# Reordering the prologue for block 0 on ScalarE, VectorE and TensorE: context splits, x normalisation and transposes, and the Wq split

A Trainium2 kernel in raw Bass, reviewed for correctness before it was run.

## The reference

~~~python
import numpy as np
import jax
import jax.numpy as jnp
def _softmax(x, axis=-1):
    return jax.nn.softmax(x, axis=axis)
def _gelu(x):
    return jax.nn.gelu(x, approximate=True)
def _silu(x):
    return jax.nn.silu(x)
def _sigmoid(x):
    return jax.nn.sigmoid(x)
def _layernorm(x, axis=-1, eps=1e-05):
    m = jnp.mean(x, axis=axis, keepdims=True)
    v = jnp.var(x, axis=axis, keepdims=True)
    return (x - m) / jnp.sqrt(v + eps)
def _scatter_add(tgt, idx, src, axis=0):
    return tgt.at[idx].add(src)
def _segment_sum(src, seg, n):
    return jax.ops.segment_sum(src, seg, n)
kernel_name = 'mk_flamingo_gated_d1_seqx_r4_cf50c5'
def setup_inputs(seed: int=0):
    np.random.seed(seed)
    _w = jnp.asarray
    def _rec_inputs():
        import jax
        import jax.numpy as jnp
        _rk = jax.random.key(seed)
        x = 7.22e-05 + 1 * jax.random.normal(jax.random.fold_in(_rk, 1), (8, 256, 512), jnp.float32)
        _lenS = 256 - jax.random.randint(jax.random.fold_in(_rk, 7), (8,), 0, max(1, 256 // 4) + 1, jnp.int32)
        _lenS2 = 256 - jax.random.randint(jax.random.fold_in(_rk, 8), (8,), 0, max(1, 256 // 4) + 1, jnp.int32)
        _ctx_2048P = jax.random.normal(jax.random.fold_in(_rk, 11), (8, 16, 512), jnp.float32)
        _ctx_2048c = jax.random.dirichlet(jax.random.fold_in(_rk, 511), 0.3 * jnp.ones((16,), jnp.float32), (8, 256))
        _ctx_2048t = jnp.einsum('bsk,bkd->bsd', _ctx_2048c, _ctx_2048P)
        _ctx_2048t = _ctx_2048t * jax.lax.rsqrt(jnp.mean(jnp.square(_ctx_2048t)) + 1e-12) * 0.953939
        ctx_2048 = 4.13588e-05 + 0.999923 * (_ctx_2048t + 0.3 * jax.random.normal(jax.random.fold_in(_rk, 611), (8, 256, 512), jnp.float32))
        _g = jax.random.normal(jax.random.fold_in(_rk, 9001), (2, 1), jnp.float32)
        _g = jnp.sign(_g) * jnp.maximum(jnp.abs(_g), 1.0) + (_g == 0) * 1.0
        g_xattn = _g[0]
        g_ffn = _g[1]
        return (x, ctx_2048, g_xattn, g_ffn)
    x, ctx_2048, g_xattn, g_ffn = _rec_inputs()
    def _L0_xattn_setup():
        import jax, jax.numpy as jnp
        import numpy as np
        import math
        EMBED = 512
        HEADS = 32
        GROUPS = 8
        GROUP_HEADS = HEADS // GROUPS
        HEAD_DIM = EMBED // HEADS
        B, S = (4, 256)
        key = jax.random.key(seed)
        ks = jax.random.split(key, 8)
        sc = 0.02
        return {'q': jax.random.normal(ks[0], (B, S, EMBED), jnp.float32), 'k': jax.random.normal(ks[1], (B, S, EMBED), jnp.float32), 'v': jax.random.normal(ks[2], (B, S, EMBED), jnp.float32), 'Wq': jax.random.normal(ks[3], (EMBED, EMBED), jnp.float32) * sc, 'Wk': jax.random.normal(ks[4], (GROUPS * HEAD_DIM, EMBED), jnp.float32) * sc, 'Wv': jax.random.normal(ks[5], (GROUPS * HEAD_DIM, EMBED), jnp.float32) * sc, 'Wfc': jax.random.normal(ks[6], (EMBED, EMBED), jnp.float32) * sc, 'bfc': jnp.zeros((EMBED,), jnp.float32)}
    _L0_xattn_all = _L0_xattn_setup()
    _L0_xattn_in = {k: v for k, v in _L0_xattn_all.items() if k in ('Wq', 'Wk', 'Wv', 'Wfc', 'bfc')}
    del _L0_xattn_all
    def _L0_ffn_setup():
        import jax, jax.numpy as jnp
        import numpy as np
        HIDDEN = 512
        INTER = 2048
        MOE_INTER = 256
        N_ROUTED = 8
        NUM_LOCAL = 8
        TOP_K = 2
        B, S = (4, 512)
        def _mlp(x, gw, uw, dw):
            g = x @ gw.T
            u = x @ uw.T
            return g * jax.nn.sigmoid(g) * u @ dw.T
        key = jax.random.key(seed)
        ks = jax.random.split(key, 8)
        std = 0.02
        return {'hidden_states': jax.random.normal(ks[0], (B, S, HIDDEN), jnp.float32), 'router_weight': jax.random.normal(ks[1], (N_ROUTED, HIDDEN), jnp.float32) * std, 'sh_gate': jax.random.normal(ks[2], (INTER, HIDDEN), jnp.float32) * std, 'sh_up': jax.random.normal(ks[3], (INTER, HIDDEN), jnp.float32) * std, 'sh_down': jax.random.normal(ks[4], (HIDDEN, INTER), jnp.float32) * std, 'r_gate': jax.random.normal(ks[5], (MOE_INTER, HIDDEN), jnp.float32) * std, 'r_up': jax.random.normal(ks[6], (MOE_INTER, HIDDEN), jnp.float32) * std, 'r_down': jax.random.normal(ks[7], (HIDDEN, MOE_INTER), jnp.float32) * std}
    _L0_ffn_all = _L0_ffn_setup()
    _L0_ffn_in = {k: v for k, v in _L0_ffn_all.items() if k in ('router_weight', 'sh_gate', 'sh_up', 'sh_down', 'r_gate', 'r_up', 'r_down')}
    del _L0_ffn_all
    return {'x': x, 'ctx_2048': ctx_2048, 'g_xattn': g_xattn, 'g_ffn': g_ffn, 'L0_xattn_Wq': _L0_xattn_in['Wq'], 'L0_xattn_Wk': _L0_xattn_in['Wk'], 'L0_xattn_Wv': _L0_xattn_in['Wv'], 'L0_xattn_Wfc': _L0_xattn_in['Wfc'], 'L0_xattn_bfc': _L0_xattn_in['bfc'], 'L0_ffn_router_weight': _L0_ffn_in['router_weight'], 'L0_ffn_sh_gate': _L0_ffn_in['sh_gate'], 'L0_ffn_sh_up': _L0_ffn_in['sh_up'], 'L0_ffn_sh_down': _L0_ffn_in['sh_down'], 'L0_ffn_r_gate': _L0_ffn_in['r_gate'], 'L0_ffn_r_up': _L0_ffn_in['r_up'], 'L0_ffn_r_down': _L0_ffn_in['r_down']}
def reference(x, ctx_2048, g_xattn, g_ffn, L0_xattn_Wq, L0_xattn_Wk, L0_xattn_Wv, L0_xattn_Wfc, L0_xattn_bfc, L0_ffn_router_weight, L0_ffn_sh_gate, L0_ffn_sh_up, L0_ffn_sh_down, L0_ffn_r_gate, L0_ffn_r_up, L0_ffn_r_down):
    import jax
    import jax.numpy as jnp
    def _L0_xattn_ref(q, k, v, Wq, Wk, Wv, Wfc, bfc):
        import jax, jax.numpy as jnp
        import numpy as np
        import math
        EMBED = 512
        HEADS = 32
        GROUPS = 8
        GROUP_HEADS = HEADS // GROUPS
        HEAD_DIM = EMBED // HEADS
        B, S = (4, 256)
        N, S_, _ = q.shape
        qh = (q @ Wq.T).reshape(N, S_, HEADS, HEAD_DIM).transpose(0, 2, 1, 3)
        kh = (k @ Wk.T).reshape(N, S_, GROUPS, HEAD_DIM).transpose(0, 2, 1, 3)
        vh = (v @ Wv.T).reshape(N, S_, GROUPS, HEAD_DIM).transpose(0, 2, 1, 3)
        kh = jnp.repeat(kh, GROUP_HEADS, axis=1)
        vh = jnp.repeat(vh, GROUP_HEADS, axis=1)
        score = jnp.einsum('bhqd,bhkd->bhqk', qh, kh) / math.sqrt(HEAD_DIM)
        attn = jax.nn.softmax(score, axis=-1)
        out = jnp.einsum('bhqk,bhkd->bhqd', attn, vh)
        out = out.transpose(0, 2, 1, 3).reshape(N, S_, EMBED)
        return out @ Wfc.T + bfc
    def _L0_ffn_ref(hidden_states, router_weight, sh_gate, sh_up, sh_down, r_gate, r_up, r_down):
        import jax, jax.numpy as jnp
        import numpy as np
        HIDDEN = 512
        INTER = 2048
        MOE_INTER = 256
        N_ROUTED = 8
        NUM_LOCAL = 8
        TOP_K = 2
        B, S = (4, 512)
        def _mlp(x, gw, uw, dw):
            g = x @ gw.T
            u = x @ uw.T
            return g * jax.nn.sigmoid(g) * u @ dw.T
        Bsz, Seq, H = hidden_states.shape
        x = hidden_states.reshape(-1, H)
        logits = x.astype(jnp.float32) @ router_weight.astype(jnp.float32).T
        topk_vals, topk_idx = jax.lax.top_k(logits, TOP_K)
        topk_w = jax.nn.softmax(topk_vals, axis=-1)
        slot_mask = (topk_idx < NUM_LOCAL).astype(topk_w.dtype)
        comb_w = jnp.sum(topk_w * slot_mask, axis=-1).astype(x.dtype)
        shared = _mlp(x, sh_gate, sh_up, sh_down)
        routed = _mlp(x, r_gate, r_up, r_down) * comb_w[:, None]
        return (shared + routed).reshape(Bsz, Seq, H)
    x = x + jnp.tanh(g_xattn[0]) * _L0_xattn_ref(_layernorm(x, axis=-1), ctx_2048, ctx_2048, L0_xattn_Wq, L0_xattn_Wk, L0_xattn_Wv, L0_xattn_Wfc, L0_xattn_bfc)
    x = x + jnp.tanh(g_ffn[0]) * _L0_ffn_ref(_layernorm(x, axis=-1), L0_ffn_router_weight, L0_ffn_sh_gate, L0_ffn_sh_up, L0_ffn_sh_down, L0_ffn_r_gate, L0_ffn_r_up, L0_ffn_r_down)
    return x
_drawn_inputs = setup_inputs
def setup_inputs(seed=0):
    import zlib
    import numpy as np
    out = dict(_drawn_inputs(seed))
    spreads = {'L0_xattn_bfc': (0.0, 0.1)}
    factors = {'L0_xattn_Wq': 8.0, 'L0_xattn_Wk': 8.0, 'L0_ffn_router_weight': 8.0}
    for name, (base, spread) in spreads.items():
        noise = np.random.default_rng([zlib.crc32(name.encode()), seed]).standard_normal(out[name].shape)
        drawn = base * np.exp(spread * noise) if base else spread * noise
        out[name] = jnp.asarray(drawn.astype(out[name].dtype))
    for name, factor in factors.items():
        out[name] = (out[name] * factor).astype(out[name].dtype)
    return out
~~~

## The kernel before

This version passed the check below.

Parts that the change does not touch are left out, as marked.

~~~python
import numpy as np
import concourse.bass as bass
from concourse import mybir
from contextlib import ExitStack
B, S, D = 8, 256, 512
HEADS, GROUPS, DH = 32, 8, 16
SHARED, ROUTED, EXPERTS = 2048, 256, 8
P = 128
T = B * S
DC = D // P
BLOCK = 2 * S
BLOCKS = T // BLOCK
TILES = BLOCK // P
HC = P // DH
CHUNKS = HEADS // HC
STEPS = 2 * CHUNKS
RH = HEADS // GROUPS
KV = GROUPS * DH
UNITS = 8
CONSTS = 2
SM = P // 2 + 1
MROW = SM
ST = MROW + 1
VW = 32
SC = 256
SECTIONS = (SHARED + ROUTED) // SC
IC = SC // P
GUW = DC * SC
SECW = 2 * GUW + IC * D
EPS = 1e-5
def build(nc, x, ctxT, wq, wk, wv, wfc, bfc, g_x, g_f, w_ffn, w_r, out):
    f32, f32r = mybir.dt.float32, mybir.dt.float32r
    ALU, ACT, AX = mybir.AluOpType, mybir.ActivationFunctionType, mybir.AxisListType
    q_scr = nc.dram_tensor("q_scr", (2, BLOCKS, CHUNKS, P, BLOCK), f32, kind="Internal").ap()
    k_scr = nc.dram_tensor("k_scr", (2, BLOCKS, P, BLOCK), f32, kind="Internal").ap()
    with ExitStack() as ctx:
        def sem(name):
            return ctx.enter_context(nc.semaphore(name))
        def sb(name, shape, dt=f32, where=ctx):
            return where.enter_context(nc.sbuf_tensor(name, shape, dt))
# ... lines 41 to 109 left out
        bank = [ctx.enter_context(nc.psum_tensor(f"bank{i}", [P, 512], f32)) for i in range(8)]
        STB, OTB, TPB, PJ = bank[2:4], bank[4], bank[5], bank[6:8]
# ... lines 112 to 142 left out
        LOTS = (0, TILES, (BLOCKS - 1) * TILES, BLOCKS * TILES)
# ... lines 144 to 292 left out
        def _(pool):
            g = nc.gpsimd
            def cx_low(tb, c):
                pool.wait_ge(cx_hi, DC * tb + c + 1)
                g.tensor_tensor(cx_l[:, c % 2, :], cx_raw[:, c % 2, :], cx_h[:, c % 2, :].bitcast(f32),
# ... lines 298 to 323 left out
            def body(t, first, last):
                for s in range(STEPS):
# ... lines 326 to 328 left out
                    if s in (1, 3):
                        cx_low(t + 1, s - 1)
                        cx_low(t + 1, s)
                    if first and s == 4:
                        deviations(2)
# ... lines 334 to 341 left out
                    pool.wait_ge(f_add, TILES * BLOCKS)
                    pool.wait_ge(a_lo, STEPS * BLOCKS)
                if not isinstance(sc, int) or sc >= 2:
                    pool.wait_ge(y_full, TILES * BLOCKS * (sc - 1))
                pool.sem_inc(pool_waits)
                g.tensor_copy(w_h[par][:, :], w_raw[:, par, :]).then_inc(ffn_w_hi, 1)
                pool.wait_ge(ffn_w_hi, sc + 1)
                g.tensor_tensor(w_l[par][:, :], w_raw[:, par, :], w_h[par][:, :].bitcast(f32),
                                ALU.subtract).then_inc(ffn_w_ok, 1)
            blocks(pool, body)
            split_w(0, 0)
            for lot, (a, b) in enumerate(((0, 12), (12, 16))):
                pool.wait_ge(ln2_var, b)
                root(1, a, b)
                pool.wait_ge(var_ok, lot + len(LOTS))
                g.tensor_tensor(rstd[:, 1, a:b], rstd[:, 1, a:b], power[:, 0:b - a], ALU.pow).then_inc(rs2_ok, 1)
            split_w(1, 1)
            with pool.Fori(0, (SECTIONS - 3) // 2) as i:
                split_w(2 * i + 2, 0)
                split_w(2 * i + 3, 1)
            split_w(SECTIONS - 1, 0)
        @block.scalar
        def _(act):
            def copy(out, in_):
                return nc.scalar.activation(out, in_, ACT.Copy)
            def normalise(lot, i, slot):
                tile = xa[:, bass.ds(i, 1), :].rearrange("p a d -> p (a d)")
                return nc.scalar.activation(xn[:, slot, :], tile, ACT.Identity,
                                            bias=nmr[:, lot, bass.ds(i, 1)], scale=rstd[:, lot, bass.ds(i, 1)])
            def xn_tile(tb, j):
                if not (isinstance(tb, int) and tb == 0):
                    act.wait_ge(x_tr, TILES * (tb - 1) + j + 1)
                if j == 0:
                    act.wait_ge(nm_ok, tb + 1 if isinstance(tb, int) and tb < 2 else len(LOTS) - 1)
                normalise(0, TILES * tb + j, j).then_inc(xn_ok, 1)
            def cx_high(tb, c):
                act.wait_ge(in_cx[c % 2], 16 * (2 * tb + c // 2 + 1))
                if not (isinstance(tb, int) and tb == 0 and c < 2):
                    act.wait_ge(cx_used, DC * tb + c - 1)
                copy(cx_h[:, c % 2, :], cx_raw[:, c % 2, :]).then_inc(cx_hi, 1)
            def x_high(tb, j):
                act.wait_ge(x_tr, TILES * tb + j + 1)
                if not (isinstance(tb, int) and tb == 0):
                    act.wait_ge(q_pr, CHUNKS * tb)
                copy(xnT_h[:, :, j * P:(j + 1) * P],
                     x_bank(tb, j)[:, :].rearrange("p (c q) -> p c q", c=DC)).then_inc(x_hi, 1)
            def q_high(tb, oc):
                act.wait_ge(q_pr, CHUNKS * tb + oc + 1)
                if isinstance(tb, int) and tb == 0:
                    if oc >= 2:
                        act.wait_ge(q_wr[oc - 2], 32)
                else:
                    act.wait_ge(q_wr[(oc + 2) % 4], 32 * (tb + 1) if oc >= 2 else 32 * tb)
                copy(qx_h[:, oc % 2, :], PJ[(oc + 1) % 2][:, :]).then_inc(q_hi, 1)
            def k_high(tb):
                act.wait_ge(k_pr, tb + 1)
                if not (isinstance(tb, int) and tb == 0):
                    act.wait_ge(k_wr, 32 * tb)
                copy(kx_h[:, :], PJ[0][:, :]).then_inc(k_hi, 1)
            def v_copy(tb):
                act.wait_ge(cx_used, DC * (tb + 1))
                if not (isinstance(tb, int) and tb == 0):
                    act.wait_ge(vt_tr, 2 * tb)
                copy(vT[:, :], PJ[1][:, :]).then_inc(v_cp, 1)
            def vt_copy(tb, bb):
                act.wait_ge(vt_tr, 2 * tb + bb + 1)
                if not (isinstance(tb, int) and tb == 0):
                    act.wait_ge(pv_ok, 4 * (STEPS * (tb - 1) + CHUNKS * (bb + 1)))
                copy(vals[:, bb, :, :, 0:DH],
                     PJ[(bb + 1) % 2][:, 0:S].rearrange("p (k g d) -> p k g d", k=S // P, g=GROUPS)).then_inc(vt_cp, 1)
            def m_copy(n):
                act.wait_ge(mt_tr, n + 1)
                if not (isinstance(n, int) and n == 0):
                    act.wait_ge(m_rd, 32 * n)
                nc.scalar.activation(mT[:, :], TPB[0:16, 0:P], ACT.Copy, scale=-1.0).then_inc(mt_cp, 1)
            def wq_high(half):
                act.wait_ge(in_wq, 16)
                w = slice(half * DC * D // 2, (half + 1) * DC * D // 2)
                copy(wq_h[:, :, :].rearrange("p c n -> p (c n)")[:, w], wq_raw[:, w]).then_inc(w_hi, 1)
            act.wait_ge(in_wkv, 32)
            copy(wkv_h[:, :, :, :].rearrange("p a c n -> p (a c n)"), wkv_raw).then_inc(w_hi, 1)
            cx_high(0, 0)
            cx_high(0, 1)
            xn_tile(0, 0)
            xn_tile(0, 1)
            wq_high(0)
            cx_high(0, 2)
            xn_tile(0, 2)
            cx_high(0, 3)
            xn_tile(0, 3)
            x_high(0, 0)
            x_high(0, 1)
            wq_high(1)
            x_high(0, 2)
            x_high(0, 3)
            k_high(0)
            v_copy(0)
            act.wait_ge(in_vectors, 64)
            nc.scalar.activation(tgx[:, :], gates[:, 0:1], ACT.Tanh).then_inc(gate_ok, 1)
            nc.scalar.activation(tgf[:, :], gates[:, 1:2], ACT.Tanh).then_inc(gate_ok, 1)
            q_high(0, 0)
            q_high(0, 1)
            q_high(0, 2)
            m_copy(0)
            vt_copy(0, 0)
            act.wait_ge(in_wfc, 16)
            copy(wfc_h[:, :, :].rearrange("p c n -> p (c n)"), wfc_raw[:, :]).then_inc(w_hi, 1)
            q_high(0, 3)
            act.wait_ge(wq_ok, 2)
            act.wait_ge(wkv_ok, 1)
            def a_high(n, c, batch):
                act.wait_ge(at_ok, n + 1)
                last_batch = isinstance(batch, int) and batch == B - 1
                if isinstance(n, int) and n == 0:
                    act.wait_ge(wfc_ok, 1)
                if last_batch:
                    for oc in (2, 3):
                        act.wait_ge(q_wr[oc], 32 * BLOCKS)
                elif not (isinstance(batch, int) and batch == 0):
                    act.wait_ge(f_mm, 2 * batch)
                copy(a_split(True, last_batch)[:, c, :], aT[:, :]).then_inc(a_hi, 1)
            def x2_tile(i):
                if i == 0 or i == 12:
                    act.wait_ge(nm2_ok, 1 if i == 0 else 2)
                if i < TILES:
                    act.wait_ge(x_tr, T // P - TILES + i + 1)
                else:
                    act.wait_ge(x2_tr, i - TILES + 1)
                normalise(1, i, i % 4).then_inc(xn2_ok, 1)
            def body(t, first, last):
                nx = t + 1
                for s in range(STEPS):
                    n = STEPS * t + s
                    for u in range(UNITS):
                        p = u // 2
                        act.wait_ge(st_full, UNITS * n + u + 1)
                        if u % 2 == 0 and not (first and s == 0):
                            act.wait_ge(pv_ok, 4 * (n - 1) + p + 1)
                        nc.scalar.activation(probs[:, p, 2 * (u % 2):2 * (u % 2) + 2, :],
                                             STB[u % 2][:, :].rearrange("p (r q) -> p r q", r=2),
                                             ACT.Exp, scale=float(DH) ** -0.5).then_inc(exp_ok, 1)
                        if s == 0 and u == 2 and not last:
                            x_high(nx, 0)
                        if u == 2 and (not last or s + 1 < STEPS):
                            m_copy(n + 1)
                        if u == split_unit(s) and not (first and s == 0):
                            a_high(n - 1, (s - 1) % CHUNKS, 2 * t + (s - 1) // CHUNKS)
                        if s == 2 and u == 2:
                            vt_copy(t, 1)
                        if last and (s, u) in ((6, 3), (6, 7), (7, 3), (7, 7)):
                            x2_tile(2 * (s - 6) + u // 7)
                        if last:
                            continue
                        if s == 0 and u < 2:
                            xn_tile(nx, u)
                        if s == 0 and u == 5:
                            x_high(nx, 1)
                        if s == 1 and u in (1, 3):
                            xn_tile(nx, 2 + u // 2)
                        if s == 1 and u in (2, 6):
                            cx_high(nx, u // 4)
                        if s == 1 and u in (5, 7):
                            x_high(nx, u // 2)
                        if s == 2 and u == 7:
                            q_high(nx, 0)
                        if s == 3 and u in (2, 4):
                            cx_high(nx, 1 + u // 2)
                        if s == 3 and u == 7:
                            k_high(nx)
                        if s == 4 and u == 6:
                            v_copy(nx)
                        if s == 5 and u == 7:
                            q_high(nx, 1)
                        if s == 6 and u == 4:
                            q_high(nx, 2)
                        if s == 7 and u == 4:
                            q_high(nx, 3)
# ... lines 519 to 547 left out
                            for i in ahead:
                                x2_high(i)
                    for ic in range(IC):
                        act.wait_ge(hid_ok, IC * k + ic + 1)
                        if not (head and b < 2):
                            act.wait_ge(y_full, TILES * (k - 1))
                        copy(hT_h[:, b % 2, ic, :], hid[:, ic, :]).then_inc(h_hi, 1)
            sections(act, section)
        @block.vector
        def _(dve):
            v = nc.vector
            def low(out, psum, high):
                return v.tensor_tensor(out, psum, high.bitcast(f32), ALU.subtract)
            def aggregate(lot, i, done):
                v.bn_aggr(mv[:, lot, i, :], stats[:, i, :]).then_inc(done, 1)
            def x_low(tb, j):
                dve.wait_ge(x_hi, TILES * tb + j + 1)
                sl = slice(j * P, (j + 1) * P)
                low(xnT_l[:, :, sl], x_bank(tb, j)[:, :].rearrange("p (c q) -> p c q", c=DC),
                    xnT_h[:, :, sl]).then_inc(x_lo, 1)
            def q_low(tb, oc):
                dve.wait_ge(q_hi, CHUNKS * tb + oc + 1)
                low(qx_l[:, oc % 2, :], PJ[(oc + 1) % 2][:, :], qx_h[:, oc % 2, :]).then_inc(q_lo, 1)
            def k_low(tb):
                dve.wait_ge(k_hi, tb + 1)
                low(kx_l[:, :], PJ[0][:, :], kx_h[:, :]).then_inc(k_lo, 1)
            def maximum(n, u, par):
                qt, g2, half = u // 2 % 2, u // 4, u % 2
                dve.wait_ge(sm_full, UNITS * n + u + 1)
                if u == 0 and not (isinstance(n, int) and n < 2):
                    dve.wait_ge(mt_tr, n - 1)
                at = qt * HC + g2 * RH + half * 2
                v.tensor_reduce(mcol[:, par, at:at + 2], bank[u % sm_banks(n)][:, :].rearrange("p (r k) -> p r k", r=2),
                                AX.X, ALU.max).then_inc(max_ok, 1)
            def tile_of(f):
                return xa[:, bass.ds(f, 1), :].rearrange("p a d -> p (a d)")
            def f_sum(t, bb, qt):
                f = TILES * t + 2 * bb + qt
                dve.wait_ge(f_mm, f + 1)
                dve.wait_ge(xb_ok, f + 1)
                v.scalar_tensor_tensor(tile_of(f), PJ[qt][:, :], tgx[:, :], tile_of(f),
                                       ALU.mult, ALU.add).then_inc(f_add, 1)
            def f_stats(t, bb, qt):
                f = TILES * t + 2 * bb + qt
                dve.wait_ge(f_add, f + 1)
                dve.wait_ge(ln1_var, T // P)
                v.bn_stats(stats[:, bass.ds(f, 1), :].rearrange("p a k -> p (a k)"), tile_of(f)).then_inc(ln2_stats, 1)
            def norm_rows(lot):
                a, b = LOTS[lot], LOTS[lot + 1]
                dve.wait_ge(rs_ok, lot + 1)
                v.scalar_tensor_tensor(nmr[:, 0, a:b], mv[:, 0, a:b, 0], -1.0, rstd[:, 0, a:b],
                                       ALU.mult, ALU.mult).then_inc(nm_ok, 1)
            def statistics(t):
                dve.wait_ge(in_x[t], 16)
                for i in range(TILES * t, TILES * (t + 1)):
                    tile_stats(i)
                aggregates(t)
            def tile_stats(i):
                v.bn_stats(stats[:, i, :], xa[:, i, :]).then_inc(ln1_stats, 1)
            def aggregates(t):
                dve.wait_ge(ln1_stats, TILES * (t + 1))
                for i in range(TILES * t, TILES * (t + 1)):
                    aggregate(0, i, ln1_var)
            def cx_low(c):
                dve.wait_ge(cx_hi, c + 1)
                low(cx_l[:, c % 2, :], cx_raw[:, c % 2, :], cx_h[:, c % 2, :]).then_inc(cx_split, 1)
            def wq_low(half):
                dve.wait_ge(w_hi, half + 2)
                w = slice(half * DC * D // 2, (half + 1) * DC * D // 2)
                low(wq_l[:, :, :].rearrange("p c n -> p (c n)")[:, w], wq_raw[:, w],
                    wq_h[:, :, :].rearrange("p c n -> p (c n)")[:, w]).then_inc(wq_ok, 1)
            def wfc_low():
                dve.wait_ge(w_hi, 4)
                low(wfc_l[:, :, :].rearrange("p c n -> p (c n)"), wfc_raw[:, :],
                    wfc_h[:, :, :].rearrange("p c n -> p (c n)")).then_inc(wfc_ok, 1)
            v.memset(k_st[0:ST, :, :, :].bitcast(f32), 1.0).then_inc(consts, 1)
            statistics(0)
            dve.wait_ge(w_hi, 1)
            v.tensor_tensor(wkv_l[:, :, :, :].rearrange("p a c n -> p (a c n)"), wkv_raw,
                            wkv_h[:, :, :, :].rearrange("p a c n -> p (a c n)").bitcast(f32),
                            ALU.subtract).then_inc(wkv_ok, 1)
            cx_low(0)
            cx_low(1)
            norm_rows(0)
            cx_low(2)
            wq_low(0)
            cx_low(3)
            x_low(0, 0)
            x_low(0, 1)
            wq_low(1)
            x_low(0, 2)
            x_low(0, 3)
            k_low(0)
            statistics(1)
            q_low(0, 0)
            dve.wait_ge(gate_ok, 2)
            v.tensor_scalar(tbias[:, :], tbias[:, :], tgx[:, :], None, ALU.mult).then_inc(tb_ok, 1)
            q_low(0, 1)
            statistics(2)
            q_low(0, 2)
            for u in range(UNITS):
                maximum(0, u, 0)
            for u in range(UNITS):
                maximum(1, u, 1)
            wfc_low()
            q_low(0, 3)
            norm_rows(1)
            v.memset(wr[:, :, :], 0.0).then_inc(wr_ok, 1)
            dve.wait_ge(wr_ok, 1)
            v.tensor_copy(wr[:, :, 0:EXPERTS], wr_raw[:, :].rearrange("p (c e) -> p c e", c=DC)).then_inc(wr_ok, 1)
            def a_low(n, c, last_batch):
                dve.wait_ge(a_hi, n + 1)
                low(a_split(False, last_batch)[:, c, :], aT[:, :], a_split(True, last_batch)[:, c, :]).then_inc(a_lo, 1)
            def norm2_rows(lot, a, b):
                dve.wait_ge(rs2_ok, lot + 1)
                v.scalar_tensor_tensor(nmr[:, 1, a:b], mv[:, 1, a:b, 0], -1.0, rstd[:, 1, a:b],
                                       ALU.mult, ALU.mult).then_inc(nm2_ok, 1)
            def o_turn(n):
                dve.wait_ge(pv_ok, 4 * n + 4)
                v.transpose(oB[:, :, :].rearrange("p b w -> p (b w)"), OTB[:, :]).then_inc(ob_ok, 1)
            def inverse(n):
                dve.wait_ge(ob_ok, n + 1)
                v.reciprocal(rden[:, :], oB[:, :, DH]).then_inc(rden_ok, 1)
            def divide(n):
                dve.wait_ge(rden_ok, n + 1)
                inv = rden[:, :].rearrange("p (g b) -> p g b", g=2).unsqueeze(3).to_broadcast([P, 2, S // VW, DH])
                v.tensor_tensor(oN[:, :, :].rearrange("p b (g d) -> p g b d", g=2),
                                oB[:, :, 0:DH].rearrange("p (g b) d -> p g b d", g=2), inv, ALU.mult).then_inc(norm_ok, 1)
                dve.wait_ge(norm_ok, n + 1)
                if not (isinstance(n, int) and n == 0):
                    dve.wait_ge(a_lo, n)
                v.transpose(aT[:, :], oN[:, :, :].rearrange("p b w -> p (b w)")).then_inc(at_ok, 1)
            def body(t, first, last):
                nx = t + 1
                for s in range(STEPS):
                    n = STEPS * t + s
                    prev = not (first and s == 0)
                    for u in range(UNITS):
                        if not last or s + 2 < STEPS:
                            maximum(n + 2, u, s % 2)
                        if not last and s in (3, 6) and u == 0:
                            q_low(nx, s // 6)
                        if not last and s == 0 and u == 3:
                            x_low(nx, 0)
                        if first and s in (2, 3) and u in (4, 7):
                            dve.wait_ge(in_x[BLOCKS - 1], 16)
                            tile_stats(T // P - TILES + 2 * (s - 2) + u // 7)
                        if first and s == 4 and u == 0:
                            aggregates(BLOCKS - 1)
                        if first and s == 5 and u == 0:
                            norm_rows(2)
                        if prev:
                            if u == 1:
                                o_turn(n - 1)
                            if u == 2:
                                inverse(n - 1)
                            if u == 3:
                                divide(n - 1)
                            if u == split_unit(s) + 1:
                                a_low(n - 1, (s - 1) % CHUNKS, last and s > CHUNKS)
                        if s == 1 and u in (0, 4) and not first:
                            f_sum(t - 1, 1, u // 4)
                        if s in (2, 3) and u == 5 and not first:
                            f_stats(t - 1, 1, s - 2)
                        if s == 5 and u in (0, 5) and not last:
                            f_sum(t, 0, u // 5)
                        if last and (s, u) in ((5, 5), (6, 0)):
                            f_sum(t, 0, s - 5)
                        if s == 7 and u in (1, 4):
                            f_stats(t, 0, u // 4)
                        if last and s == 5 and u == 7:
                            norm2_rows(0, 0, 12)
                        if last:
                            continue
                        if s == 0 and u == 6:
                            x_low(nx, 1)
                        if s == 1 and u == 6:
                            x_low(nx, 2)
                        if s == 2 and u == 0:
                            x_low(nx, 3)
                        if s == 4 and u == 0:
                            k_low(nx)
# ... lines 730 to 736 left out
            N = STEPS * BLOCKS
# ... lines 738 to 820 left out
        def _(pe):
            mm = nc.tensor.matmul
            N = STEPS * BLOCKS
# ... lines 824 to 827 left out
            def tr(out, in_):
                return nc.tensor.transpose(out, in_, ident[:, :])
            def x_job(tb, j):
                pe.wait_ge(xn_ok, TILES * tb + j + 1)
                for c in range(DC):
                    last = tr(x_bank(tb, j)[:, c * P:(c + 1) * P], xn[:, j, c * P:(c + 1) * P])
                last.then_inc(x_tr, 1)
            def q_part(tb, oc, c):
                if c == 0:
                    pe.wait_ge(x_lo, TILES * (tb + 1))
                w = slice(oc * P, (oc + 1) * P)
                last = three(PJ[(oc + 1) % 2][:, :], wq_h[:, c, w], wq_l[:, c, w], xnT_h[:, c, :], xnT_l[:, c, :],
                             c == 0, c == DC - 1)
                if c == DC - 1:
                    last.then_inc(q_pr, 1)
            def kv_part(tb, a, c):
                pe.wait_ge(cx_split, DC * tb + c + 1)
                last = three(PJ[a][:, :], wkv_h[:, a, c, :], wkv_l[:, a, c, :], cx_h[:, c % 2, :], cx_l[:, c % 2, :],
                             c == 0, c == DC - 1)
                if a == 1:
                    last.then_inc(cx_used, 1)
                elif c == DC - 1:
                    last.then_inc(k_pr, 1)
            def vt_job(tb, bb):
                pe.wait_ge(v_cp, tb + 1)
                for kt in range(S // P):
                    last = tr(PJ[(bb + 1) % 2][:, kt * P:(kt + 1) * P], vT[:, bb * S + kt * P:bb * S + (kt + 1) * P])
                last.then_inc(vt_tr, 1)
            def f_part(t, bb, qt, c, last_batch=False):
                if qt == 0:
                    pe.wait_ge(a_lo, STEPS * t + CHUNKS * bb + c + 1)
                w = slice(qt * P, (qt + 1) * P)
                a_h, a_l = a_split(True, last_batch), a_split(False, last_batch)
                last = three(PJ[qt][:, :], a_h[:, c, w], a_l[:, c, w], wfc_h[:, c, :], wfc_l[:, c, :],
                             c == 0, c == DC - 1)
                if c == DC - 1:
                    last.then_inc(f_mm, 1)
            def sm_unit(n, u, bb, c):
                qt, g2, half = u // 2 % 2, u // 4, u % 2
                banks = sm_banks(n)
                if not (isinstance(n, int) and n == 0 and u < banks):
                    pe.wait_ge(max_ok, UNITS * n + u + 1 - banks)
                for j in range(2):
                    h = g2 * RH + half * 2 + j
                    last = mm(bank[u % banks][:, j * S:(j + 1) * S], q_st[0:SM, c, h, qt * P:(qt + 1) * P],
                              k_st[0:SM, bb, 2 * c + g2, :], start=True, stop=True)
                last.then_inc(sm_full, 1)
            def st_unit(n, u, bb, c):
                g2, kt, half = u // 4, u // 2 % 2, u % 2
                if not (isinstance(n, int) and n == 0 and u < 2):
                    pe.wait_ge(exp_ok, UNITS * n + u - 1)
                h = g2 * RH + half * 2
                mm(STB[u % 2][:, :], k_st[0:ST, bb, 2 * c + g2, kt * P:(kt + 1) * P], q_st[0:ST, c, h:h + 2, :],
                   start=True, stop=True).then_inc(st_full, 1)
            def pv_unit(n, p, bb, c):
                g2, kt = p // 2, p % 2
                pe.wait_ge(exp_ok, UNITS * n + 2 * p + 2)
                if p == 0 and not (isinstance(n, int) and n == 0):
                    pe.wait_ge(ob_ok, n)
                for r in range(RH):
                    last = mm(OTB[32 * r:32 * r + VW, g2 * S:(g2 + 1) * S], vals[:, bb, kt, 2 * c + g2, :],
                              probs[:, p, r, :], start=kt == 0, stop=kt == 1)
                last.then_inc(pv_ok, 1)
            def mt_job(n, par):
                pe.wait_ge(max_ok, UNITS * n + UNITS)
                tr(TPB[0:16, 0:P], mcol[:, par, :]).then_inc(mt_tr, 1)
            def x2_job(i):
                pe.wait_ge(xn2_ok, i + 1)
                if i < 2:
                    pe.wait_ge(max_ok, UNITS * N)
                elif i < 4:
                    pe.wait_ge(exp_ok, UNITS * N)
                elif i < 2 * TILES:
                    done, count = ((ob_ok, N), (mt_cp, N), (f_add, T // P - 1), (f_add, T // P))[i - TILES]
                    pe.wait_ge(done, count)
                elif i < 3 * TILES:
                    pe.wait_ge(x2_lo, i - TILES + 1)
                else:
                    pe.wait_ge(acc_ok, i - 3 * TILES + 1)
                for c in range(DC):
                    last = tr(x2_bank(i)[:, c * P:(c + 1) * P], xn[:, i % 4, c * P:(c + 1) * P])
                last.then_inc(x2_tr, 1)
            pe.wait_ge(ident_ok, 1)
            pe.wait_ge(wkv_ok, 1)
            for c in range(DC):
                kv_part(0, 0, c)
                kv_part(0, 1, c)
                if c > 0:
                    x_job(0, c - 1)
            x_job(0, DC - 1)
            pe.wait_ge(wq_ok, 2)
            def q_job(oc, done, count):
                pe.wait_ge(done, count)
                for c in range(DC):
                    q_part(0, oc, c)
            q_job(0, v_cp, 1)
            q_job(1, k_lo, 1)
            q_job(2, q_lo, 1)
            pe.wait_ge(consts, CONSTS)
            pe.wait_ge(k_rd[0], 48)
            pe.wait_ge(q_rd[0], 48)
            for u in range(UNITS):
                sm_unit(0, u, 0, 0)
            mt_job(0, 0)
            pe.wait_ge(q_lo, 3)
            vt_job(0, 0)
            pe.wait_ge(q_rd[1], 48)
            for u in range(UNITS):
                sm_unit(1, u, 0, 1)
            q_job(3, q_lo, 2)
            def body(t, first, last):
                nx = t + 1
                for s in range(STEPS):
                    n = STEPS * t + s
                    bb, c = s // CHUNKS, s % CHUNKS
                    e = s + 2
                    te = t if e < STEPS else nx
                    be, ce = e % STEPS // CHUNKS, e % CHUNKS
                    look = not last or e < STEPS
                    for u in range(UNITS):
                        if look:
                            if u == 0:
                                pe.wait_ge(q_rd[ce], 48 * (2 * te + be + 1))
                                pe.wait_ge(k_rd[be], 48 * (te + 1))
                            sm_unit(n + 2, u, be, ce)
                        if u == 0:
                            pe.wait_ge(m_rd, 32 * (n + 1))
                        st_unit(n, u, bb, c)
                        if u == 1 and not (first and s == 0):
                            pv_unit(n - 1, 3, (s - 1) % STEPS // CHUNKS, (s - 1) % CHUNKS)
                        if u == 3 and c == 0:
                            pe.wait_ge(vt_cp, 2 * t + bb + 1)
                        if u in (3, 5, 7):
                            pv_unit(n, u // 2 - 1, bb, c)
                        if u == 2 and (not last or s + 1 < STEPS):
                            pe.wait_ge(mt_cp, n + 1)
                            mt_job(n + 1, (s + 1) % 2)
                        part = u % 4
                        if s == 0 and not last:
                            if u == 1:
                                pe.wait_ge(q_lo, CHUNKS * t + 4)
                                x_job(nx, 0)
                            if u == 3:
                                pe.wait_ge(vt_cp, 2 * t + 1)
                                x_job(nx, 1)
                        if s == 0 and u >= 4 and not first:
                            if u == 4 and last:
                                pe.wait_ge(q_lo, CHUNKS * t + 4)
                            if u == 4 and not last:
                                pe.wait_ge(x_lo, TILES * nx + 1)
                            f_part(t - 1, 1, 0, part)
                        if s == 1 and u < 4 and not first:
                            if u == 0 and last:
                                pe.wait_ge(vt_cp, 2 * t + 1)
                            if u == 0 and not last:
                                pe.wait_ge(x_lo, TILES * nx + 2)
                            f_part(t - 1, 1, 1, part)
                        if s == 1 and u in (4, 6) and not last:
                            if first:
                                pe.wait_ge(x_lo, TILES * nx + u // 2 - 1)
                            else:
                                pe.wait_ge(f_add, TILES * t + u // 2 - 3)
                            x_job(nx, u // 2)
                        if s == 2 and u == 1:
                            if last:
                                pe.wait_ge(f_add, TILES * t - 1)
                            else:
                                pe.wait_ge(x_lo, TILES * nx + 3)
                            vt_job(t, 1)
                        if s == 2 and u >= 4 and not last:
                            q_part(nx, 0, part)
                        if s == 3 and not last:
                            if u == 0:
                                pe.wait_ge(vt_cp, 2 * t + 2)
                            if u == 1:
# ... lines 1003 to 1051 left out
            G, U, Y = bank[0:4:2], bank[1:4:2], bank[4:8]
# ... lines 1053 to 1116 left out
_OUT = (B, S, D)
def kernel(**inputs):
# ... lines 1119 to 1142 left out
    args = {k: nc.dram_tensor(k, v.shape, mybir.dt.from_np(v.dtype), kind="ExternalInput").ap()
            for k, v in arrays.items()}
    out = nc.dram_tensor("out", (T, D), mybir.dt.float32, kind="ExternalOutput").ap()
# ... lines 1146 to 1149 left out
~~~

## The change

The change shortens the start-up of the attention phase. It moves the first half of the Wq split later on ScalarE and VectorE, so that the normalised x tiles and the last context chunk, which TensorE waits for first, are produced sooner. On TensorE the last x transpose job moves into the key/value projection loop, where it fills the time spent waiting for the split of context chunk 3. The arithmetic and the steady-state loop stay as they were.

~~~diff
--- before.py
+++ after.py
@@ -423,14 +423,14 @@
             cx_high(0, 0)
             cx_high(0, 1)
             xn_tile(0, 0)
             xn_tile(0, 1)
-            wq_high(0)
+            xn_tile(0, 2)
             cx_high(0, 2)
-            xn_tile(0, 2)
-            cx_high(0, 3)
             xn_tile(0, 3)
             x_high(0, 0)
+            cx_high(0, 3)
+            wq_high(0)
             x_high(0, 1)
             wq_high(1)
             x_high(0, 2)
             x_high(0, 3)
@@ -629,11 +629,11 @@
             cx_low(0)
             cx_low(1)
             norm_rows(0)
             cx_low(2)
+            x_low(0, 0)
+            cx_low(3)
             wq_low(0)
-            cx_low(3)
-            x_low(0, 0)
             x_low(0, 1)
             wq_low(1)
             x_low(0, 2)
             x_low(0, 3)
@@ -913,9 +913,10 @@
                 kv_part(0, 0, c)
                 kv_part(0, 1, c)
                 if c > 0:
                     x_job(0, c - 1)
-            x_job(0, DC - 1)
+                if c == 2:
+                    x_job(0, DC - 1)
             pe.wait_ge(wq_ok, 2)
             def q_job(oc, done, count):
                 pe.wait_ge(done, count)
                 for c in range(DC):
~~~

## The check

The check is the build for the chip, then a run in the instruction-level simulator with its race detector on. The run must end, and the outputs must be finite and agree with the reference within bounds. The ways it can end:

A. it passes
B. a data race: two accesses to the same memory (SBUF, PSUM or DRAM) that nothing orders, a PSUM bank conflict among them
C. a semaphore race: a wait that different increments can meet, or an increment or clear that is not ordered with a wait and can change what the wait sees
D. deadlock or hang: instructions wait on each other for ever, whether the build finds the cycle, the simulator stops, or the run times out
E. NaN or inf turns up in an output or on the way
F. wrong values: finite, but they differ from the reference by more than the check allows
G. a read of memory that was never written or still holds another tile's data, or an access out of bounds
H. the build refuses the kernel: no space, an operand or instruction that the hardware rules do not allow, or a check of the builder such as low-precision accumulation
I. the chip stops the program with an error

## The review, before the run

**x transposes against the x_high copies (highest risk).** `DC` is 4. In the PE loop `x_job(0, c - 1)` runs job 0 at c=1, job 1 at c=2 and job 2 at c=3. The new lines `if c == 2: x_job(0, DC - 1)` put job 3 straight after job 1. The PE order is therefore 0, 1, 3, 2, where it used to be 0, 1, 2, 3.

Every job ends with `last.then_inc(x_tr, 1)`, a bare count that does not name the job:

- x_tr = 1 after job 0
- x_tr = 2 after job 1
- x_tr = 3 after job 3
- x_tr = 4 after job 2

ScalarE still consumes in index order. `x_high(tb, j)` does `act.wait_ge(x_tr, TILES * tb + j + 1)` and then reads `x_bank(tb, j)`. `x_high(0, 2)` waits for 3, which job 3 now satisfies, and reads the bank that job 2 writes. Job 2 comes after both `kv_part(0, ·, 3)` calls.

Another path could still order the two. Before `x_high(0, 2)`, ACT has waited on in_wkv, in_cx, nm_ok, cx_used >= 1 and >= 2, in_wq, and x_tr up to 3. All PE increments among these precede `kv_part(0, 0, 3)`. The first wait that covers job 2 is x_tr >= 4 in `x_high(0, 3)`, one instruction too late. So a TensorE write and a ScalarE read of one PSUM bank are unordered.

Simulated timing does not rescue it. From the end of `cx_high(0, 3)`:

- ACT runs two 1024-element Wq copies and one 512-element copy, roughly 2.6 µs, before `x_high(0, 2)`.
- In the same span DVE does `cx_low(3)`, about 0.6 µs. PE then does the two `three(...)` products and four transposes.

The two sides finish at similar times. If ACT is early it reads a bank whose transposes have not landed. If it is late, the order is still accidental.

**x_high(0, 3).** It waits for 4, when both job 2 and job 3 are done. Safe.

**xn slots.** Job 3 waits xn_ok >= 4 and job 2 waits xn_ok >= 3. ACT now writes tiles 0, 1, 2, 3 in order, so both counts are right. The reuse in `xn_tile(1, j)` comes after ACT has passed x_tr >= 4. Safe.

**Deadlock.**

- `cx_high(0, 2)` needs cx_used 1, from PE at c=0.
- `xn_tile(0, 3)` needs nothing newer, so job 3 is reachable.
- `x_high(0, 0)` needs x_tr 1, from PE at c=1.
- `cx_high(0, 3)` needs cx_used 2, also from c=1.
- DVE `x_low(0, 0)` needs x_hi 1, which ACT gives before `cx_high(0, 3)`. `cx_low(3)` then needs cx_hi 4.
- PE at c=3 needs cx_split 4.

There is no cycle.

**cx_h and cx_l slots.** `cx_high(0, 2)` and `cx_high(0, 3)` keep their cx_used waits. `cx_low(2)` and `cx_low(3)` inherit the order through cx_hi. Safe.

**w_hi counts.** The ACT order is still wkv, wq half 0, wq half 1, wfc, giving 1 to 4. `wq_low(half)` waits half + 2 and `wfc_low` waits 4. The PE wait `wq_ok, 2` still covers both halves. Safe.

**x_low.** It waits x_hi >= j + 1, and ACT increments x_hi in index order. Its first operand is the same bank, so job 2's bank is read by DVE only after the faulty ACT read. `x_low(0, 2)` has no order after job 2 of its own.

**Steady state.** `body` issues jobs 0, 1, 2, 3 in order, so later blocks are untouched. Shapes, dtypes and instruction forms do not change, so the build has nothing new to refuse.

**Least trusted place:** `if c == 2: x_job(0, DC - 1)` beside the counting wait in `x_high`. The race detector should report the read of `x_bank(0, 2)` against job 2's transposes. A NaN read or an unwritten-memory report would come first only if ACT is clearly ahead.

Chances: A 4%, B 80%, C 3%, D 2%, E 4%, F 2%, G 4%, H 0.5%, I 0.5%.

Forecast: B.

## The result

The version failed with a data race.

~~~text
PsumBankConflict: PSUM bank conflict (core 0): Activation READ(bank2) and the earlier PE WRITE(bank2) both use PSUM bank 2, partitions 0-31, and nothing orders them: the earlier instruction is PE instruction #39 and engine Activation is only synchronized with PE instructions through #30. Two engines may not access one 2048-byte PSUM bank within the same 32-partition quadrant at the same time, reads included and whether or not their bytes overlap (here partitions 0-127 on PE and 0-127 on Activation): the bank is one single-ported RAM per partition and the hardware does not arbitrate. On trn2 the NEFF runs to completion and NRT reports TRAINIUM_NC_ERROR_TYPE_PSUM_COLLISION (NRT_EXEC_COMPLETED_WITH_ERR, code 1004), a colliding read can return corrupted data and a colliding Activation or DVE write is mostly dropped; measured for every pairing of a PE write, an Activation read or write and a DVE read or write in one block, clean across quadrants and across banks. Order the two with a semaphore wait, or put them on different banks. (neuron-cc's scheduler fences such pairs, in a pass concourse does not run; Tile serializes the accesses to each PSUM bank.)
Prior Instruction I-4162 :  PE Matmult out=[dt.float32@bank2_set+256:[[512, 128], [1, 128]]] in=[dt.float32@ident_set:[[128, 128], [1, 128]], dt.float32@xn_set+1280:[[2048, 128], [1, 128]]] start_tensor_calc=True stop_tensor_calc=True is_transpose=True tile_size=(128, 128) tile_position=(0, 0) 
Current Instruction I-785 : ACT Activation wait:S[x_tr]>=3 out=[dt.float32r@xnT_h_set+256:[[2048, 128], [512, 4], [1, 128]]] in=[dt.float32@bank2_set:[[512, 128], [1, 512]], 0, 1, 0] func=ActivationFunctionType.Copy  update:S[x_hi]++1
~~~

## The repair

A later version passed the same check. Against the failing version:

~~~diff
--- before.py
+++ after.py
@@ -906,22 +906,20 @@
                     pe.wait_ge(acc_ok, i - 3 * TILES + 1)
                 for c in range(DC):
                     last = tr(x2_bank(i)[:, c * P:(c + 1) * P], xn[:, i % 4, c * P:(c + 1) * P])
                 last.then_inc(x2_tr, 1)
             pe.wait_ge(ident_ok, 1)
             pe.wait_ge(wkv_ok, 1)
             for c in range(DC):
                 kv_part(0, 0, c)
                 kv_part(0, 1, c)
-                if c > 0:
-                    x_job(0, c - 1)
-                if c == 2:
-                    x_job(0, DC - 1)
+                for j in ((), (0, 1, 2), (3,), ())[c]:
+                    x_job(0, j)
             pe.wait_ge(wq_ok, 2)
             def q_job(oc, done, count):
                 pe.wait_ge(done, count)
                 for c in range(DC):
                     q_part(0, oc, c)
             q_job(0, v_cp, 1)
             q_job(1, k_lo, 1)
             q_job(2, q_lo, 1)
             pe.wait_ge(consts, CONSTS)
~~~

## Why

**What the message names.** The Activation instruction waits `S[x_tr]>=3` and writes `xnT_h_set+256`. `x_high` writes columns `j * P`, and 256 = 2 × 128, so this is `x_high(0, 2)`, reading bank 2. The PE transpose reads `xn_set+1280`. `x_job` reads `xn[:, j, c * P:...]`, whose slots are 512 wide, and 1280 = 2 × 512 + 2 × 128. That is job 2, third transpose (c = 2), which also fits its output at `bank2_set+256`. So ACT reads tile 2's bank without being ordered after the job that fills it.

**How the order was lost.** Each job ends in `last.then_inc(x_tr, 1)`, a plain count. `x_high(tb, j)` takes the count as a job number: `act.wait_ge(x_tr, TILES * tb + j + 1)`. The failing loop runs job 0 at c = 1, job 1 at c = 2, job 3 also at c = 2 through `if c == 2: x_job(0, DC - 1)`, and job 2 at c = 3. The third increment therefore comes from job 3. `x_high(0, 2)` may pass on it while job 2 still lies behind `kv_part(0, 0, 3)` and `kv_part(0, 1, 3)`.

The tool's numbers agree. Suppose each `three(...)` issues three matmuls; its definition is left out above. Counting matmuls from 1:

- c = 0: 6 instructions.
- c = 1: 6 plus 4 for job 0, up to 16.
- c = 2: 6 plus 4 for job 1 and 4 for job 3, up to 30.
- c = 3: 6 up to 36, then job 2 as 37 to 40.

Job 3's last transpose is then #30, which is how far Activation is synchronized, and job 2's third transpose is #39. Both match the message. ACT's first wait that covers job 2 is `x_tr` >= 4 in `x_high(0, 3)`, one call too late.

`x_low(0, 2)` on VectorE reads the same bank behind `x_hi` >= 3, so it too lacked an order after job 2. The tool stopped before saying anything about it.

**The repair.** `for j in ((), (0, 1, 2), (3,), ())[c]: x_job(0, j)` issues jobs 0, 1, 2 at c = 1 and job 3 at c = 2. Issue order equals index order again, so `x_tr` = 3 means that jobs 0 to 2 are done. This is a cure: the wait that was there now covers the writes that it guards, and no wait was removed or loosened.

The essential part is job 2 before job 3. Moving jobs 1 and 2 forward to c = 1 is scheduling. It adds no cycle: job 2 needs `xn_ok` >= 3, and ACT runs `xn_tile(0, 2)` before `cx_high(0, 2)`, whose only wait on PE is for the c = 0 `cx_used`. The passing version keeps the ScalarE and VectorE reorderings, so those lines have nothing to do with the fault.

Putting `x_job(0, DC - 1)` back after the loop, as in the version before the change, would also restore the order (not run with the new ACT and DVE order). Making `x_high(0, 2)` wait for 4 would cover job 2 too (not run).

**Not settled.** The message shows that the third transpose came before the ACT read in the simulation. It does not show what values the read returned.

## On a chip

Yes, it can do harm. The Trainium skill's PSUM page says that a TensorE write and a ScalarE read in one bank and quadrant at the same time are not arbitrated: the run ends with status 1004 and the read mostly returns wrong data. By the code, a read that gets ahead of job 2 also takes bank contents from before the transposes; whether either happens in a given run depends on timing, and no chip run is shown.

## The review in hindsight

The review was right. The deciding step was to write out the new PE order, "0, 1, 3, 2", and set it beside what each count of `x_tr` had come to mean: "x_tr = 3 after job 3". It then took a consumer whose wait the swap satisfies too early, `x_high(0, 2)`, went through ACT's earlier waits for another path to job 2, and found that the first cover is `x_tr` >= 4 in `x_high(0, 3)`. The tool reported exactly that pair.

It also judged the timing sensibly. It said that the two sides finish close together and that a late ACT read would still be unordered. The message, with the third transpose of job 2 already ahead of the read, fits that. It noted correctly that `x_low(0, 2)` had no order of its own, and it cleared the ACT and DVE moves, which the passing version keeps.

## What to carry to other kernels

When producer jobs that share one counting semaphore are reordered, write down which job each count stands for after the change, and check every consumer that reads the count as a job index. On TensorE, where matmuls complete in program order, a wait for n shows that the first n jobs issued have ended, whatever their index. To issue a later job early, keep index order by moving the earlier jobs forward with it, as the repair does, and check that their own inputs do not depend on the work that they now precede, and that nothing still uses the memory that they write.
